# A change to a kernel

A Trainium2 kernel in Tile for eight cores. Each change is traced through the code before it is run; then its result is given, and at the end why.

## The inputs

From the reference program:

~~~python
kernel_name = 'mk_flamingo_gated_d1_seqx_r4_ce8df3'
~~~

The reference program's inputs, by name, type and shape, before any split over the cores:

~~~text
x: bfloat16 [4, 512, 512]
ctx_1024: bfloat16 [4, 512, 256]
g_xattn: bfloat16 [1]
g_ffn: bfloat16 [1]
L0_xattn_in_proj_w: bfloat16 [512, 256]
L0_xattn_conv_w: bfloat16 [512, 4]
L0_xattn_conv_b: bfloat16 [512]
L0_xattn_x_proj_w: bfloat16 [48, 512]
L0_xattn_dt_proj_w: bfloat16 [512, 16]
L0_xattn_dt_proj_b: bfloat16 [512]
L0_xattn_A_log: bfloat16 [512, 16]
L0_xattn_D: bfloat16 [512]
L0_ffn_gate_w: bfloat16 [16, 512]
L0_ffn_w13: bfloat16 [16, 704, 512]
L0_ffn_w2: bfloat16 [16, 512, 352]
L0_ffn_sw13: bfloat16 [1408, 512]
L0_ffn_sw2: bfloat16 [512, 704]
~~~

## The kernel

This version passes the check below.

~~~python
from concourse import mybir
import concourse.bass as bass
from concourse.masks import make_identity
from concourse.replica_groups import get_cc_xor_peer_info
F32 = mybir.dt.float32
BF = mybir.dt.bfloat16
I32 = mybir.dt.int32
ALU = mybir.AluOpType
AF = mybir.ActivationFunctionType
ET = mybir.EngineType
B2 = ("core_a", "core_b")
L = 128
NU = 4
CL = 256
NCH = 2
G = 4
BY_DMA = (8, 0, 1, 2, 3, 4, 5, 6)
BY_PE = (7,)
ORDER = BY_DMA + BY_PE
def input_shard_spec():
    return {
        "x": (B2, None, None),
        "ctx_1024": (B2, None, None),
        "L0_xattn_dt_proj_w": ("hbm", None),
        "L0_xattn_dt_proj_b": ("hbm",),
        "L0_xattn_A_log": ("hbm", None),
        "L0_xattn_D": ("hbm",),
        "L0_ffn_w13": ("hbm", None, None),
        "L0_ffn_w2": ("hbm", None, None),
        "L0_ffn_sw2": (None, "hbm"),
    }
def kernel(tc, ins, outs):
    nc = tc.nc
    out = outs[0]
    pid = nc.partition_id()
    half = pid % 2
    own = half * 256
    oth = 256 - own
    sides = (own, oth)
    x = ins["x"]
    ctx = ins["ctx_1024"]
    w13 = ins["L0_ffn_w13"]
    w2 = ins["L0_ffn_w2"]
    sw13 = ins["L0_ffn_sw13"]
    sw2 = ins["L0_ffn_sw2"]
    inw = ins["L0_xattn_in_proj_w"]
    cwd = ins["L0_xattn_conv_w"]
    cbd = ins["L0_xattn_conv_b"]
    xpd = ins["L0_xattn_x_proj_w"]
    gw = ins["L0_ffn_gate_w"]
    ALL = [list(range(8))]
    def bcast(ap, shape):
        return ap.broadcast_to(shape)
    with tc.sbuf_pool(name="const", bufs=1) as cp, tc.sbuf_pool(name="work", bufs=2) as wp, tc.tile_pool(name="dram", bufs=1, space=bass.MemoryType.DRAM) as dp, tc.psum_pool(name="ps", bufs=1) as pb, tc.manual_schedule(engines={ET.PE, ET.DVE, ET.Activation, ET.Pool, ET.SP}):
        pro_cm = tc.sbuf_pool(name="pro", bufs=1)
        pro = pro_cm.__enter__()
        def s1tile(shape, dt):
            return pb.tile(shape, dt, name="s1", tag="s1", bufs=2)
        def gutile(shape, dt):
            return pb.tile(shape, dt, name="gu", tag="gu", bufs=4)
        identf = pro.tile([128, 128], F32, name="identf")
        make_identity(nc, identf[:])
        ident = cp.tile([128, 128], BF, name="ident")
        nc.vector.tensor_copy(ident[:], identf[:])
        warm = pro.tile([128, 1], F32, name="warm")
        nc.scalar.activation(warm[:], identf[:, 0:1], AF.Tanh)
        cn = pro.tile([128, 4, 256], BF, name="cn")
        wn = pro.tile([128, 4, 256], BF, name="wn")
        cw = pro.tile([128, 4, 4], BF, name="cw")
        cbr = cp.tile([1, 2, 256], BF, name="cbr")
        xpn = pro.tile([48, 2, 256], BF, name="xpn")
        dtn = pro.tile([128, 2, 16], BF, name="dtn")
        dtT = cp.tile([17, 256], BF, name="dtT")
        Al = pro.tile([128, 2, 16], BF, name="Al")
        Dv = pro.tile([128, 2, 1], BF, name="Dv")
        gx = pro.tile([128, 2], BF, name="gx")
        xe = pro.tile([128, 2, 512], BF, name="xe")
        xtok = cp.tile([128, 4, 512], BF, name="xtok")
        gn = pro.tile([16, 512], BF, name="gn")
        nc.sync.dma_start(out=cn[:], in_=ctx[0, :, :].rearrange("(a p) d -> p a d", p=128))
        for i, o in enumerate(sides):
            nc.sync.dma_start(out=wn[:, 2 * i:2 * i + 2, :], in_=inw[bass.ds(o, 256), :].rearrange("(a p) d -> p a d", p=128))
        for i, o in enumerate(sides):
            nc.gpsimd.dma_start(out=cw[:, 2 * i:2 * i + 2, :], in_=cwd[bass.ds(o, 256), :].rearrange("(a p) d -> p a d", p=128))
        for i, o in enumerate(sides):
            nc.gpsimd.dma_start(out=cbr[:, i, :], in_=cbd[bass.ds(o, 256)].rearrange("(o e) -> o e", o=1))
        for i, o in enumerate(sides):
            nc.gpsimd.dma_start(out=xpn[:, i, :], in_=xpd[:, bass.ds(o, 256)])
        nc.sync.dma_start(out=xe[:], in_=x[0, bass.ds(own, 256), :].rearrange("(a p) l -> p a l", p=128))
        nc.sync.dma_start(out=dtn[:], in_=ins["L0_xattn_dt_proj_w"][:, :].rearrange("(a p) r -> p a r", p=128))
        nc.sync.dma_start(out=Al[:], in_=ins["L0_xattn_A_log"][:, :].rearrange("(a p) r -> p a r", p=128))
        nc.sync.dma_start(out=dtT[16:17, :], in_=ins["L0_xattn_dt_proj_b"][:].rearrange("(o e) -> o e", o=1))
        nc.gpsimd.dma_start(out=gx[:, 0:1], in_=ins["g_xattn"][:].rearrange("(o e) -> o e", o=1).broadcast_to([128, 1]))
        nc.gpsimd.dma_start(out=gx[:, 1:2], in_=ins["g_ffn"][:].rearrange("(o e) -> o e", o=1).broadcast_to([128, 1]))
        nc.gpsimd.dma_start(out=Dv[:], in_=ins["L0_xattn_D"][:].rearrange("(a p o) -> p a o", p=128, o=1))
        W13 = [cp.tile([128, 4, 704], BF, name=f"w13_{e}") for e in range(9)]
        W2 = [cp.tile([128, 3, 512], BF, name=f"w2_{e}") for e in range(9)]
        def load_expert(e):
            if e < 8:
                nc.sync.dma_start_transpose(out=W13[e][:], in_=w13[e, :, :])
                s2 = w2[e, :, :]
            else:
                for i in range(2):
                    nc.sync.dma_start_transpose(out=W13[e][:, :, 352 * i:352 * i + 352], in_=sw13[bass.ds(half * 352 + 704 * i, 352), :])
                s2 = sw2[:, :]
            nc.sync.dma_start_transpose(out=W2[e][:, 0:2, :], in_=s2[:, 0:256])
            nc.sync.dma_start_transpose(out=W2[e][:, 2, :], in_=s2[:, 224:352])
        nc.gpsimd.dma_start(out=xtok[:], in_=x[0, :, :].rearrange("(a p) l -> p a l", p=128))
        nc.gpsimd.dma_start(out=gn[0:8, :], in_=gw[bass.ds(half * 8, 8), :])
        nc.gpsimd.dma_start(out=gn[8:16, :], in_=gw[bass.ds(8 - half * 8, 8), :])
        ones = cp.tile([128, 128], BF, name="ones")
        nc.vector.memset(ones[:], 1.0)
        onr = cp.tile([1, 256], BF, name="onr")
        nc.vector.memset(onr[:], 1.0)
        dta = cp.tile([17, 512], BF, name="dta")
        nc.vector.memset(dta[:], 1.0)
        xs = cp.tile([128, 4, 515], BF, name="xs")
        nc.vector.memset(xs[:, :, 0:3], 0.0)
        diag = cp.tile([128, 16, 128], BF, name="diag")
        diagD = cp.tile([128, 2, 128], BF, name="diagD")
        tg = cp.tile([128, 2], F32, name="tg")
        An = cp.tile([128, 2, 16], F32, name="An")
        hT = cp.tile([128, 2, 4, 128], BF, name="hT")
        hTf = hT[:].rearrange("p k a b -> p k (a b)")
        WT = cp.tile([128, 2, 4, 128], BF, name="WT")
        xpT = cp.tile([128, 4, 48], BF, name="xpT")
        gT = cp.tile([128, 4, 16], BF, name="gT")
        U = cp.tile([128, 4, 512], BF, name="U")
        sz = cp.tile([128, 2, 512], BF, name="sz")
        delta = cp.tile([128, 2, 512], F32, name="delta")
        du = cp.tile([128, 2, 512], BF, name="du")
        hlast = cp.tile([128, 2, 16], BF, name="hlast")
        dAs = cp.tile([128, 4, G, CL], F32, name="dAs")
        fa = dAs[:].rearrange("p a g l -> p (a g l)").bitcast(BF).rearrange("p (u r f) -> p u r f", r=8, u=2)
        bcd = dp.tile([NCH, 32, CL], BF, name="bcd")
        yfs = [cp.tile([128, 2, 2, 256], BF, name=f"yf{c}") for c in range(NCH)]
        def ident_b(n):
            return ident[:].rearrange("p (o b) -> p o b", o=1).broadcast_to([128, n, 128])
        def ln_stats_ops(srcs, res, pool):
            n = len(srcs)
            mv = pool.tile([128, n, 2], F32, name="mv")
            sts = [pool.tile([128, 6], F32, name=f"st{i}") for i in range(n)]
            ve = pool.tile([128, n], F32, name="rq_ve")
            hv = pool.tile([128, n], F32, name="rq_hv")
            sh = pool.tile([128, n], I32, name="rq_sh")
            y = pool.tile([128, n], F32, name="rq_y")
            a = pool.tile([128, n], F32, name="rq_a")
            ops = []
            for i in range(n):
                ops.append(lambda i=i: nc.vector.bn_stats(sts[i][:], srcs[i]))
            for i in range(n):
                ops.append(lambda i=i: nc.vector.bn_aggr(mv[:, i, :], sts[i][:]))
            ops.append(lambda: nc.vector.tensor_scalar(ve[:], mv[:, :, 1], 1e-5, None, ALU.add))
            ops.append(lambda: nc.vector.tensor_scalar(sh[:], ve[:].bitcast(I32), 1, None, ALU.arith_shift_right))
            ops.append(lambda: nc.vector.tensor_scalar(hv[:], ve[:], -0.5, None, ALU.mult))
            ops.append(lambda: nc.vector.tensor_scalar(y[:].bitcast(I32), sh[:], -1.0, 1597463007.0, ALU.mult, ALU.add))
            for _ in range(2):
                ops.append(lambda: nc.vector.tensor_tensor(a[:], y[:], y[:], ALU.mult))
                ops.append(lambda: nc.vector.tensor_tensor(a[:], a[:], hv[:], ALU.mult))
                ops.append(lambda: nc.vector.scalar_tensor_tensor(y[:], a[:], 1.5, y[:], ALU.add, ALU.mult))
            res.append((mv, y))
            return ops
        BC = {}
        ready = set()
        bcs = {}
        fill = []
        def pop_fill(k=1):
            for _ in range(k):
                if fill:
                    fill.pop(0)()
        def bc_dma(c, g):
            BCt = wp.tile([128, 2, G, CL], BF, name="BC", bufs=4)
            nc.gpsimd.dma_start(out=BCt[:].rearrange("p s n l -> p s (n l)"), in_=bcd[c, :, :].rearrange("(o s n) l -> o s (n l)", o=1, s=2)[:, :, G * CL * g:G * CL * (g + 1)].broadcast_to([128, 2, G * CL]))
            BC[c, g] = BCt
        def bc_pe(c, g):
            BCt = wp.tile([128, 2, G, CL], BF, name="BC", bufs=4)
            for sd in range(2):
                for q in range(2):
                    p = gutile([128, 2, CL], F32)
                    for j in range(2):
                        row = 16 * sd + g * G + 2 * q + j
                        nc.tensor.matmul(p[:, j, :], ident[0:32, row:row + 1].broadcast_to([32, 128]), bcs[c][:], start=True, stop=True)
                    nc.vector.tensor_copy(BCt[:, sd, 2 * q:2 * q + 2, :], p[:])
            BC[c, g] = BCt
        def pre(cs, n, gs, slow):
            for q in range(0, 4, gs):
                p1 = gutile([128, gs, n], F32)
                for j in range(gs):
                    for k in range(2):
                        nc.tensor.matmul(p1[:, j, :], WT[:, k, q + j, :], hTf[:, k, cs:cs + n], start=(k == 0), stop=(k == 1))
                nc.scalar.activation(xs[:, q:q + gs, 3 + cs:3 + cs + n], p1[:], AF.Copy)
                yield
                p2 = gutile([128, gs, n], F32)
                for j in range(gs):
                    eb = q + j
                    nc.tensor.matmul(p2[:, j, :], cbr[:, eb // 2, 128 * (eb % 2):128 * (eb % 2) + 128], onr[:, 0:n], start=True, stop=False)
                    for k in range(4):
                        nc.tensor.matmul(p2[:, j, :], diag[:, 4 * eb + k, :], xs[:, eb, cs + k:cs + k + n], start=False, stop=(k == 3))
                th = wp.tile([128, gs, n], F32, name="th", bufs=1)
                nc.scalar.activation(th[:], p2[:], AF.Tanh, scale=0.5)
                yield
                if slow:
                    yield
                nc.vector.scalar_tensor_tensor(U[:, q:q + gs, cs:cs + n], th[:], 1.0, p2[:], ALU.add, ALU.mult)
            yield
            p4 = gutile([16, n], F32)
            for eb in range(4):
                nc.tensor.matmul(p4[:], xpT[:, eb, 0:16], U[:, eb, cs:cs + n], start=(eb == 0), stop=(eb == 3))
            p3 = gutile([32, n], F32)
            for eb in range(4):
                nc.tensor.matmul(p3[:], xpT[:, eb, 16:48], U[:, eb, cs:cs + n], start=(eb == 0), stop=(eb == 3))
            nc.scalar.activation(dta[0:16, cs:cs + n], p4[:], AF.Copy)
            bc = wp.tile([32, n], BF, name="bc")
            nc.scalar.activation(bc[:], p3[:], AF.Copy)
            bcs[cs // CL] = bc
            p5 = gutile([128, 2, n], F32)
            for eb in range(2):
                nc.tensor.matmul(p5[:, eb, :], dtT[:, 128 * eb:128 * eb + 128], dta[:, cs:cs + n], start=True, stop=True)
            nc.gpsimd.dma_start(out=bcd[cs // CL, :, :], in_=bc[:])
            yield
            t = wp.tile([128, 2, n], F32, name="sp", bufs=1)
            nc.scalar.activation(t[:], p5[:], AF.Abs)
            nc.scalar.activation(t[:], t[:], AF.Exp, scale=-1.0)
            nc.scalar.activation(t[:], t[:], AF.Ln, bias=1.0)
            yield
            if slow:
                yield
            nc.vector.scalar_tensor_tensor(delta[:, :, cs:cs + n], p5[:], 0.0, t[:], ALU.max, ALU.add)
            nc.vector.scalar_tensor_tensor(du[:, :, cs:cs + n], delta[:, :, cs:cs + n], 0.5, U[:, 0:2, cs:cs + n], ALU.mult, ALU.mult)
            ready.add(cs // CL)
            yield
        def exps(s, hf):
            c, g, eb = s // 8, s % 8 // 2, s % 2
            for j in range(2 * hf, 2 * hf + 2):
                n = g * G + j
                nc.scalar.activation(dAs[:, s % 4, j, :], delta[:, eb, c * CL:c * CL + CL], AF.Exp, scale=An[:, eb, n:n + 1])
        def send_pair(cc, sem, dst, src):
            for arm in tc.SwitchCoreId([ET.Pool], n=128):
                r = arm.logical % 8
                for dx in (0, 1):
                    pi = get_cc_xor_peer_info(arm.logical, dx, node_id_4=arm.node_id_4)
                    ms = [e for e in range(16) if pi.peer_dma_mask >> e & 1]
                    take = ms[0:8] if dx == 0 else ms[-8:]
                    mask = sum(1 << e for e in take)
                    cc.remote_dma(dst[:, r % 2], src[:], remote_sem=sem, pid=pi.peer_pid, routing_id=pi.peer_routing_id, dma_engine_mask=mask)
        def scans():
            pend = []
            yp = {}
            st = {}
            def flush(keep=0):
                while len(pend) > keep:
                    c, eb, hc, last = pend.pop(0)
                    for j in range(2):
                        nc.tensor.matmul(yp[c][:, eb, :], ident[:], hc[:, j, :], start=False, stop=(last and j == 1), skip_group_check=True)
            def gate(c):
                cs = c * CL
                st["cm"] = tc.collective(replica_groups=ALL, shared_outs=[yfs[c][:]], sems=1, alternate_barrier_sems=True)
                st["cc"] = st["cm"].__enter__()
                st["yg"] = wp.tile([128, 2, CL], BF, name="yg", bufs=1)
                nc.vector.scalar_tensor_tensor(st["yg"][:], yp[c][:], tg[:, 0:1], sz[:, :, cs:cs + CL], ALU.mult, ALU.mult)
            def turn(c):
                pt = s1tile([128, 2, 2, 128], BF)
                for tb in range(2):
                    for eb in range(2):
                        nc.tensor.transpose(pt[:, tb, eb, :], st["yg"][:, eb, 128 * tb:128 * tb + 128], ident[:])
                st["ys"] = wp.tile([128, 2, 256], BF, name="ys", bufs=1)
                nc.scalar.activation(st["ys"][:].rearrange("p t (a b) -> p t a b", a=2), pt[:], AF.Copy)
            def close(c):
                st["cc"].wait_inc(st["cc"].sems[0], 16, acquire=[yfs[c][:]])
                st["cm"].__exit__(None, None, None)
            for s in range(8 * NCH):
                c, g, eb = s // 8, s % 8 // 2, s % 2
                cs = c * CL
                db = wp.tile([128, G, CL], BF, name="db")
                h = wp.tile([128, G, CL], BF, name="h", bufs=3)
                for hf in range(2):
                    hx = 2 * (s % 8) + hf
                    if s + 2 < 8 * NCH and (s + 2) // 8 in ready:
                        exps(s + 2, hf)
                    elif s + 2 < 8 * NCH:
                        late.append((s + 2, hf))
                    if hf == 0:
                        nc.vector.tensor_tensor(db[:], du[:, eb:eb + 1, cs:cs + CL].broadcast_to([128, G, CL]), BC[c, g][:, 0, :, :], ALU.mult)
                    if c > 0 and hx == 2:
                        close(c - 1)
                    for j in range(2 * hf, 2 * hf + 2):
                        n = g * G + j
                        init = 0.0 if c == 0 else hlast[:, eb, n:n + 1]
                        nc.vector.tensor_tensor_scan(h[:, j, :], dAs[:, s % 4, j, :], db[:, j, :], init, ALU.mult, ALU.add)
                        pop_fill(5)
                    hc = wp.tile([128, 2, CL], BF, name="hc", bufs=4)
                    (nc.vector if hx >= 14 else nc.gpsimd).tensor_tensor(hc[:], h[:, 2 * hf:2 * hf + 2, :], BC[c, g][:, 1, 2 * hf:2 * hf + 2, :], ALU.mult)
                    if hf == 1 and c + 1 < NCH:
                        nc.gpsimd.tensor_copy(hlast[:, eb, g * G:g * G + G], h[:, :, CL - 1])
                    if hf == 1 and eb == 1 and c + 1 < NCH:
                        want.append((c + 1, g))
                    pend.append((c, eb, hc, hx == 15))
                    if hx == 0:
                        yp[c] = pb.tile([128, 2, CL], F32, name="yp")
                        for e2 in range(2):
                            nc.tensor.matmul(yp[c][:, e2, :], diagD[:, e2, :], U[:, e2, cs:cs + CL], start=(e2 == 0), stop=False, skip_group_check=True)
                    elif hx == 15:
                        flush()
                        gate(c)
                        turn(c)
                        send_pair(st["cc"], st["cc"].sems[0], yfs[c], st["ys"])
                    else:
                        flush(2)
                    yield
            yield
            yield
            close(NCH - 1)
        want = []
        late = []
        def moe(u, mp):
            yf = yfs[u // 2]
            x1 = mp.tile([128, 512], F32, name="x1", bufs=1)
            hn = mp.tile([128, 512], BF, name="hn")
            res = []
            ops = ln_stats_ops([x1[:]], res, mp)
            (mv, rs), = res
            fill.append(lambda: nc.vector.tensor_tensor(x1[:].rearrange("p (a b) -> p a b", a=2), yf[:, :, u % 2, :], xtok[:, u, :].rearrange("p (a b) -> p a b", a=2), ALU.add))
            fill.extend(ops)
            fill.append(lambda: nc.vector.tensor_scalar(hn[:], x1[:], mv[:, 0, 0:1], rs[:], ALU.subtract, ALU.mult))
            yield
            pop_fill(99)
            pt = s1tile([128, 4, 128], BF)
            for k in range(4):
                nc.tensor.transpose(pt[:, k, :], hn[:, 128 * k:128 * k + 128], ident[:])
            hT2 = mp.tile([128, 4, L], BF, name="hT2")
            nc.scalar.activation(hT2[:], pt[:], AF.Copy)
            xh = mp.tile([128, 512], F32, name="xh")
            nc.scalar.activation(xh[:], x1[:], AF.Copy, scale=0.5)
            yield
            pl = s1tile([128, 16], F32)
            for k in range(4):
                nc.tensor.matmul(pl[:], hT2[:, k, :], gT[:, k, :], start=(k == 0), stop=(k == 3))
            t8 = mp.tile([128, 8], F32, name="t8")
            nm = mp.tile([128, 1], F32, name="nm")
            ex = mp.tile([128, 16], F32, name="ex")
            Z = mp.tile([128, 1], F32, name="Z")
            nc.vector.max(t8[:], pl[:])
            nc.vector.tensor_scalar(nm[:], t8[:, 0:1], -1.0, None, ALU.mult)
            nc.scalar.activation(ex[:], pl[:], AF.Exp, bias=nm[:], accum_out=Z[:])
            yield
            me = mp.tile([128, 16], F32, name="me")
            S = mp.tile([128, 1], F32, name="S")
            rd = mp.tile([128, 1], F32, name="rd")
            cm = mp.tile([128, 8], BF, name="cm")
            dg = mp.tile([128, 8, 128], BF, name="dg", bufs=1)
            fill.append(lambda: nc.vector.scalar_tensor_tensor(me[:], pl[:], t8[:, 5:6], ex[:], ALU.is_ge, ALU.mult, accum_out=S[:]))
            fill.append(lambda: nc.vector.scalar_tensor_tensor(rd[:], Z[:], 1e-20, S[:], ALU.mult, ALU.add))
            fill.append(lambda: nc.vector.reciprocal(rd[:], rd[:]))
            fill.append(lambda: nc.vector.tensor_scalar(cm[:], me[:, 0:8], rd[:], None, ALU.mult))
            fill.append(lambda: nc.vector.tensor_tensor(dg[:], ident_b(8), cm[:].rearrange("p (a o) -> p a o", o=1).broadcast_to([128, 8, 128]), ALU.mult))
            yield
            cbc = mp.tile([128, 8, L], BF, name="cbc")
            def spread():
                pop_fill(99)
                for q in range(2):
                    pc = s1tile([128, 4, 128], F32)
                    nc.tensor.matmul(pc[:], ones[:], dg[:, 4 * q:4 * q + 4, :], start=True, stop=True)
                    nc.scalar.activation(cbc[:, 4 * q:4 * q + 4, :], pc[:], AF.Copy)
            state = {}
            def third(idx):
                e = ORDER[idx]
                if idx == 0:
                    state["acc"] = pb.tile([128, 512], F32, name="acc")
                act = state.pop(("act", idx))
                for k in range(3):
                    nc.tensor.matmul(state["acc"][:], act[:, k, :], W2[e][:, k, :], start=(idx == 0 and k == 0), stop=(idx == 8 and k == 2))
            def second(idx):
                sg, uc = state.pop(("su", idx))
                act = mp.tile([128, 3, L], BF, name="act")
                nc.vector.tensor_tensor(act[:], sg[:], uc[:], ALU.mult)
                state["act", idx] = act
            for idx, e in enumerate(ORDER):
                pu = gutile([128, 3, L], F32)
                pg = gutile([128, 3, L], F32)
                for t, base in ((pu, 352), (pg, 0)):
                    for m, i0 in enumerate((0, 128, 224)):
                        for k in range(4):
                            nc.tensor.matmul(t[:, m, :], W13[e][:, k, base + i0:base + i0 + 128], hT2[:, k, :], start=(k == 0), stop=(k == 3))
                us = mp.tile([128, 3, L], BF, name="us")
                nc.scalar.activation(us[:], pu[:], AF.Copy)
                th = mp.tile([128, 3, L], BF, name="tht")
                nc.scalar.activation(th[:], pg[:], AF.Tanh, scale=0.5)
                if e < 8:
                    uc = mp.tile([128, 3, L], BF, name="uc", bufs=3)
                    nc.gpsimd.tensor_tensor(uc[:], us[:], cbc[:, e:e + 1, :].broadcast_to([128, 3, L]), ALU.mult)
                else:
                    uc = us
                if idx >= 1:
                    second(idx - 1)
                if idx >= 2:
                    third(idx - 2)
                if idx == 0:
                    spread()
                yield
                sg = mp.tile([128, 3, L], BF, name="s")
                nc.vector.scalar_tensor_tensor(sg[:], th[:], 1.0, pg[:], ALU.add, ALU.mult)
                state["su", idx] = (sg, uc)
                yield
            second(8)
            third(7)
            yield
            third(8)
            part = mp.tile([128, 512], BF, name="part", bufs=3)
            nc.vector.scalar_tensor_tensor(part[:], state["acc"][:], tg[:, 1:2], xh[:], ALU.mult, ALU.add)
            parts[u] = part
        parts = {}
        def pe_experts(mp):
            def load13(e):
                a = mp.tile([128, 6, 512], BF, name="nat13", bufs=1)
                nc.gpsimd.dma_start(out=a[:, 0:5, :], in_=w13[e, 0:640, :].rearrange("(a p) h -> p a h", p=128))
                nc.gpsimd.dma_start(out=a[0:64, 5, :], in_=w13[e, 640:704, :])
                return a
            def load2(e):
                b = mp.tile([128, 4, 352], BF, name="nat2", bufs=1)
                nc.gpsimd.dma_start(out=b[:], in_=w2[e, :, :].rearrange("(a p) i -> p a i", p=128))
                return b
            a = load13(BY_PE[0])
            b = load2(BY_PE[0])
            yield
            for i, e in enumerate(BY_PE):
                for q in range(3):
                    w = 256 if q < 2 else 192
                    p = s1tile([128, 4, w], BF)
                    for j in range(2):
                        m = 128 if 2 * q + j < 5 else 64
                        for k in range(4):
                            nc.tensor.transpose(p[:, k, 128 * j:128 * j + m], a[0:m, 2 * q + j, 128 * k:128 * k + 128], ident[0:m, 0:m])
                    nc.scalar.activation(W13[e][:, :, 256 * q:256 * q + w], p[:], AF.Copy)
                    if q == 2 and i + 1 < len(BY_PE):
                        a = load13(BY_PE[i + 1])
                    yield
                for q, blocks in enumerate(((0, 128), (224,))):
                    p = s1tile([128, len(blocks), 4, 128], BF)
                    for j, i0 in enumerate(blocks):
                        for k in range(4):
                            nc.tensor.transpose(p[:, j, k, :], b[:, k, i0:i0 + 128], ident[:])
                    nc.scalar.activation(W2[e][:, 2 * q:2 * q + len(blocks), :].rearrange("p a (k b) -> p a k b", k=4), p[:], AF.Copy)
                    if q == 1 and i + 1 < len(BY_PE):
                        b = load2(BY_PE[i + 1])
                    if q == 1:
                        nc.gpsimd.memset(W2[e][0:32, 2, :], 0.0)
                    yield
        fin = []
        def final_send(us, slot):
            cm = tc.collective(replica_groups=ALL, shared_outs=[fa[:, slot + i] for i in range(len(us))], sems=len(us), alternate_barrier_sems=True)
            cc = cm.__enter__()
            for arm in tc.SwitchCoreId([ET.Pool], n=128):
                r = arm.logical % 8
                pi = get_cc_xor_peer_info(arm.logical, r, node_id_4=arm.node_id_4)
                for i, u in enumerate(us):
                    cc.remote_dma(fa[:, slot + i, r], parts[u][:], remote_sem=cc.sems[i], pid=pi.peer_pid, routing_id=pi.peer_routing_id, dma_engine_mask=pi.peer_dma_mask)
            fin.append((cm, cc, us, slot))
        def final_store(mp):
            cm, cc, us, slot = fin.pop()
            for arm in tc.SwitchCoreId([ET.Pool], n=128):
                r = arm.logical % 8
                base = arm.logical - r
                if r == 0:
                    total = sum(get_cc_xor_peer_info(base + q, q, node_id_4=arm.node_id_4).peer_dma_mask.bit_count() for q in range(8))
                    for i in range(len(us)):
                        cc.wait_inc(cc.sems[i], total, acquire=[fa[:, slot + i]])
            cm.__exit__(None, None, None)
            for i, u in enumerate(us):
                fo = mp.tile([128, 4, 512], BF, name="fo", bufs=1)
                pv = fa[:, slot + i].rearrange("p (b h) f -> p b h f", h=2)
                for q in range(2):
                    nc.vector.tensor_tensor(fo[:, 2 * q:2 * q + 2, :], pv[:, 2 * q:2 * q + 2, 0, :], pv[:, 2 * q:2 * q + 2, 1, :], ALU.add)
                    nc.sync.dma_start(out=out[2 * q:2 * q + 2, u * L:u * L + L, :].rearrange("b p f -> p b f"), in_=fo[:, 2 * q:2 * q + 2, :])
        for e in BY_DMA:
            load_expert(e)
        for k in range(2):
            t = gutile([128, 4, 128], BF)
            for lb in range(4):
                nc.tensor.transpose(t[:, lb, :], cn[:, lb, 128 * k:128 * k + 128], ident[:])
            if k == 0:
                nc.vector.tensor_copy(hT[:, k, :, :], t[:])
            else:
                nc.scalar.activation(hT[:, k, :, :], t[:], AF.Copy)
        for k in range(2):
            t = gutile([128, 4, 128], BF)
            for eb in range(4):
                nc.tensor.transpose(t[:, eb, :], wn[:, eb, 128 * k:128 * k + 128], ident[:])
            if k == 0:
                nc.vector.tensor_copy(WT[:, k, :, :], t[:])
            else:
                nc.scalar.activation(WT[:, k, :, :], t[:], AF.Copy)
        for eb in range(4):
            nc.vector.tensor_tensor(diag[:, 4 * eb:4 * eb + 4, :], ident_b(4), cw[:, eb, :].rearrange("p (k o) -> p k o", o=1).broadcast_to([128, 4, 128]), ALU.mult)
        pA = pre(0, 256, 2, False)
        next(pA)
        t = s1tile([128, 4, 48], BF)
        for k in range(4):
            nc.tensor.transpose(t[:, k, :], xpn[:, k // 2, 128 * (k % 2):128 * (k % 2) + 128], ident[0:48, 0:48])
        nc.vector.tensor_scalar(xpT[:], t[:], 0.5, None, ALU.mult)
        t = s1tile([16, 2, 128], BF)
        for k in range(2):
            nc.tensor.transpose(t[:, k, :], dtn[:, k, :], ident[:])
        nc.vector.tensor_copy(dtT[0:16, :].rearrange("p (a b) -> p a b", a=2), t[:])
        nc.scalar.activation(An[:], Al[:], AF.Exp)
        nc.vector.tensor_scalar(An[:], An[:], -1.0, None, ALU.mult)
        next(pA)
        next(pA)
        next(pA)
        nc.scalar.activation(tg[:], gx[:], AF.Tanh)
        next(pA)
        res = []
        for op in ln_stats_ops([xe[:, 0, :], xe[:, 1, :]], res, pro):
            op()
        next(pA)
        for g in range(1, 4):
            bc_dma(0, g)
        pB = pre(256, 256, 2, True)
        next(pA)
        bc_pe(0, 0)
        (mvz, rsz), = res
        zs = []
        for eb in range(2):
            z = pro.tile([128, 512], F32, name="z", bufs=2)
            nc.vector.tensor_scalar(z[:], xe[:, eb, :], mvz[:, eb, 0:1], rsz[:, eb:eb + 1], ALU.subtract, ALU.mult)
            zs.append(z)
        next(pA)
        exps(0, 0)
        exps(0, 1)
        exps(1, 0)
        exps(1, 1)
        Dvf = pro.tile([128, 2], F32, name="Dvf")
        nc.vector.tensor_scalar(Dvf[:], Dv[:, :, 0], 0.5, None, ALU.mult)
        for eb in range(2):
            nc.vector.tensor_scalar(diagD[:, eb, :], ident[:], Dvf[:, eb:eb + 1], None, ALU.mult)
        ths = []
        S = scans()
        dups = list(BY_DMA)
        def clear_dup():
            nc.gpsimd.memset(W2[dups.pop(0)][0:32, 2, :], 0.0)
        def catch_up():
            keep = []
            for s, hf in late:
                if s // 8 in ready:
                    exps(s, hf)
                else:
                    keep.append((s, hf))
            late[:] = keep
        nc.vector.tensor_scalar(tg[:], tg[:], 0.5, None, ALU.mult)
        t = s1tile([128, 4, 16], BF)
        for k in range(4):
            nc.tensor.transpose(t[:, k, :], gn[:, 128 * k:128 * k + 128], ident[0:16, 0:16])
        nc.scalar.activation(gT[:], t[:], AF.Copy)
        for i in range(8):
            if i == 1:
                for eb in range(2):
                    th = pro.tile([128, 512], BF, name="thz", bufs=2)
                    nc.scalar.activation(th[:], zs[eb][:], AF.Tanh, scale=0.5)
                    ths.append(th)
            if i == 4:
                for eb in range(2):
                    nc.vector.scalar_tensor_tensor(sz[:, eb, :], ths[eb][:], 1.0, zs[eb][:], ALU.add, ALU.mult)
            next(pB, None)
            if i in (2, 3, 4, 5, 7):
                clear_dup()
            next(S)
            catch_up()
        pro_cm.__exit__(None, None, None)
        with tc.sbuf_pool(name="moew", bufs=2) as mp:
            heads = {}
            T = pe_experts(mp)
            next(T)
            for i in range(8):
                next(pB, None)
                if i >= 4 and want:
                    bc_dma(*want.pop(0))
                if i >= 3:
                    next(T, None)
                if i in (1, 3, 6):
                    clear_dup()
                next(S)
                catch_up()
            for i in range(6):
                if want:
                    bc_dma(*want.pop(0))
                next(S)
                if i == 1:
                    next(S)
                    heads[0] = moe(0, mp)
                    next(heads[0])
                if i >= 3:
                    next(heads[0])
            alive = True
            clear = [0, 1, 2, 3]
            for u in range(NU):
                for idx in range(9):
                    if idx > 0 or u == 0:
                        next(heads[u])
                    if idx == 0 and u > 0:
                        next(heads[u - 1], None)
                    if u + 1 < NU:
                        if idx == 3:
                            heads[u + 1] = moe(u + 1, mp)
                            next(heads[u + 1])
                        if idx in (5, 6, 7):
                            next(heads[u + 1])
                        if not alive:
                            pop_fill(6)
                    next(T, None)
                    if idx < 4:
                        next(T, None)
                    catch_up()
                    if alive:
                        alive = next(S, "end") != "end"
                    if not alive and clear:
                        q = clear.pop()
                        nc.scalar.activation(dAs[:, q], dAs[:, q], AF.Copy, scale=0.0)
                    next(heads[u])
                    if u == 2 and idx == 1:
                        final_send((0, 1), 0)
                    if (u, idx) in ((2, 5), (3, 6)):
                        final_store(mp)
                    if u == 3 and idx == 1:
                        final_send((2,), 0)
                if u + 1 < NU:
                    next(heads[u + 1])
                next(heads[u])
            next(heads[NU - 1], None)
            final_send((3,), 1)
            final_store(mp)
~~~

## The check

Each version is built for the chip and then run in the instruction-level simulator with its race detector on. The run must end, and the outputs must be finite and agree with the reference within bounds. A version can fail by a data race, a semaphore race, a deadlock, NaN or inf, wrong values, a read of memory that it has not written, or a refusal by the build. The simulator fills memory that was never written with NaN and refuses most reads of bytes that still belong to an earlier tile. Tile gives a tile its slot at its first write; tiles of one tag take their slots in the order in which the code first writes them, while other ready work may be reordered; a deadlock over slots is found when the kernel is built.

## Change 1, to the kernel above

~~~diff
--- before.py
+++ after.py
@@ -281,7 +281,7 @@
                         late.append((s + 2, hf))
                     if hf == 0:
                         nc.vector.tensor_tensor(db[:], du[:, eb:eb + 1, cs:cs + CL].broadcast_to([128, G, CL]), BC[c, g][:, 0, :, :], ALU.mult)
-                    if c > 0 and hx == 2:
+                    if c > 0 and hx == 1:
                         close(c - 1)
                     for j in range(2 * hf, 2 * hf + 2):
                         n = g * G + j
@@ -299,7 +299,7 @@
                         yp[c] = pb.tile([128, 2, CL], F32, name="yp")
                         for e2 in range(2):
                             nc.tensor.matmul(yp[c][:, e2, :], diagD[:, e2, :], U[:, e2, cs:cs + CL], start=(e2 == 0), stop=False, skip_group_check=True)
-                    elif hx == 15:
+                    elif hx == 15 and c + 1 < NCH:
                         flush()
                         gate(c)
                         turn(c)
@@ -307,6 +307,13 @@
                     else:
                         flush(2)
                     yield
+            flush()
+            yield
+            gate(NCH - 1)
+            yield
+            turn(NCH - 1)
+            yield
+            send_pair(st["cc"], st["cc"].sems[0], yfs[NCH - 1], st["ys"])
             yield
             yield
             close(NCH - 1)
@@ -471,6 +478,11 @@
                 for q in range(2):
                     nc.vector.tensor_tensor(fo[:, 2 * q:2 * q + 2, :], pv[:, 2 * q:2 * q + 2, 0, :], pv[:, 2 * q:2 * q + 2, 1, :], ALU.add)
                     nc.sync.dma_start(out=out[2 * q:2 * q + 2, u * L:u * L + L, :].rearrange("b p f -> p b f"), in_=fo[:, 2 * q:2 * q + 2, :])
+        def keep_warm(k):
+            t = s1tile([128, 4, 128], F32)
+            for _ in range(k):
+                nc.tensor.matmul(t[:], ident[:], ident_b(4), start=True, stop=True)
+        keep_warm(4)
         for e in BY_DMA:
             load_expert(e)
         for k in range(2):
@@ -481,6 +493,7 @@
                 nc.vector.tensor_copy(hT[:, k, :, :], t[:])
             else:
                 nc.scalar.activation(hT[:, k, :, :], t[:], AF.Copy)
+        keep_warm(1)
         for k in range(2):
             t = gutile([128, 4, 128], BF)
             for eb in range(4):
@@ -489,10 +502,12 @@
                 nc.vector.tensor_copy(WT[:, k, :, :], t[:])
             else:
                 nc.scalar.activation(WT[:, k, :, :], t[:], AF.Copy)
+        keep_warm(2)
         for eb in range(4):
             nc.vector.tensor_tensor(diag[:, 4 * eb:4 * eb + 4, :], ident_b(4), cw[:, eb, :].rearrange("p (k o) -> p k o", o=1).broadcast_to([128, 4, 128]), ALU.mult)
         pA = pre(0, 256, 2, False)
         next(pA)
+        keep_warm(2)
         t = s1tile([128, 4, 48], BF)
         for k in range(4):
             nc.tensor.transpose(t[:, k, :], xpn[:, k // 2, 128 * (k % 2):128 * (k % 2) + 128], ident[0:48, 0:48])
@@ -508,6 +523,11 @@
         next(pA)
         nc.scalar.activation(tg[:], gx[:], AF.Tanh)
         next(pA)
+        Dvf = pro.tile([128, 2], F32, name="Dvf")
+        nc.vector.tensor_scalar(Dvf[:], Dv[:, :, 0], 0.5, None, ALU.mult)
+        for eb in range(2):
+            nc.vector.tensor_scalar(diagD[:, eb, :], ident[:], Dvf[:, eb:eb + 1], None, ALU.mult)
+        nc.vector.tensor_scalar(tg[:], tg[:], 0.5, None, ALU.mult)
         res = []
         for op in ln_stats_ops([xe[:, 0, :], xe[:, 1, :]], res, pro):
             op()
@@ -519,19 +539,11 @@
         bc_pe(0, 0)
         (mvz, rsz), = res
         zs = []
-        for eb in range(2):
-            z = pro.tile([128, 512], F32, name="z", bufs=2)
-            nc.vector.tensor_scalar(z[:], xe[:, eb, :], mvz[:, eb, 0:1], rsz[:, eb:eb + 1], ALU.subtract, ALU.mult)
-            zs.append(z)
         next(pA)
         exps(0, 0)
         exps(0, 1)
         exps(1, 0)
         exps(1, 1)
-        Dvf = pro.tile([128, 2], F32, name="Dvf")
-        nc.vector.tensor_scalar(Dvf[:], Dv[:, :, 0], 0.5, None, ALU.mult)
-        for eb in range(2):
-            nc.vector.tensor_scalar(diagD[:, eb, :], ident[:], Dvf[:, eb:eb + 1], None, ALU.mult)
         ths = []
         S = scans()
         dups = list(BY_DMA)
@@ -545,7 +557,6 @@
                 else:
                     keep.append((s, hf))
             late[:] = keep
-        nc.vector.tensor_scalar(tg[:], tg[:], 0.5, None, ALU.mult)
         t = s1tile([128, 4, 16], BF)
         for k in range(4):
             nc.tensor.transpose(t[:, k, :], gn[:, 128 * k:128 * k + 128], ident[0:16, 0:16])
@@ -553,10 +564,15 @@
         for i in range(8):
             if i == 1:
                 for eb in range(2):
+                    z = pro.tile([128, 512], F32, name="z", bufs=2)
+                    nc.vector.tensor_scalar(z[:], xe[:, eb, :], mvz[:, eb, 0:1], rsz[:, eb:eb + 1], ALU.subtract, ALU.mult)
+                    zs.append(z)
+            if i == 2:
+                for eb in range(2):
                     th = pro.tile([128, 512], BF, name="thz", bufs=2)
                     nc.scalar.activation(th[:], zs[eb][:], AF.Tanh, scale=0.5)
                     ths.append(th)
-            if i == 4:
+            if i == 5:
                 for eb in range(2):
                     nc.vector.scalar_tensor_tensor(sz[:, eb, :], ths[eb][:], 1.0, zs[eb][:], ALU.add, ALU.mult)
             next(pB, None)
@@ -579,42 +595,57 @@
                     clear_dup()
                 next(S)
                 catch_up()
-            for i in range(6):
+            for i in range(2):
                 if want:
                     bc_dma(*want.pop(0))
                 next(S)
-                if i == 1:
-                    next(S)
-                    heads[0] = moe(0, mp)
-                    next(heads[0])
-                if i >= 3:
-                    next(heads[0])
+            heads[0] = moe(0, mp)
+            next(heads[0])
+            pop_fill(99)
+            next(heads[0])
+            if want:
+                bc_dma(*want.pop(0))
+            next(S)
+            next(heads[0])
+            next(heads[0])
             alive = True
+            left = {}
             clear = [0, 1, 2, 3]
+            def scan_step():
+                running[0] = running[0] and next(S, "end") != "end"
+            def head_step(u):
+                if u not in heads:
+                    heads[u] = moe(u, mp)
+                    left[u] = 4
+                if left[u]:
+                    left[u] -= 1
+                    next(heads[u])
+            running = [True]
             for u in range(NU):
                 for idx in range(9):
                     if idx > 0 or u == 0:
                         next(heads[u])
                     if idx == 0 and u > 0:
                         next(heads[u - 1], None)
+                    alive = running[0]
                     if u + 1 < NU:
-                        if idx == 3:
-                            heads[u + 1] = moe(u + 1, mp)
-                            next(heads[u + 1])
-                        if idx in (5, 6, 7):
-                            next(heads[u + 1])
+                        if idx >= 3 and (u != 1 or not alive):
+                            head_step(u + 1)
                         if not alive:
                             pop_fill(6)
+                    if want:
+                        bc_dma(*want.pop(0))
                     next(T, None)
                     if idx < 4:
                         next(T, None)
                     catch_up()
-                    if alive:
-                        alive = next(S, "end") != "end"
-                    if not alive and clear:
+                    scan_step()
+                    if not running[0] and clear:
                         q = clear.pop()
                         nc.scalar.activation(dAs[:, q], dAs[:, q], AF.Copy, scale=0.0)
                     next(heads[u])
+                    if u == 1 and idx >= 4:
+                        scan_step()
                     if u == 2 and idx == 1:
                         final_send((0, 1), 0)
                     if (u, idx) in ((2, 5), (3, 6)):
@@ -622,6 +653,8 @@
                     if u == 3 and idx == 1:
                         final_send((2,), 0)
                 if u + 1 < NU:
+                    while left.get(u + 1, 4):
+                        head_step(u + 1)
                     next(heads[u + 1])
                 next(heads[u])
             next(heads[NU - 1], None)
~~~

### Trace

1. The hunks in order.
 - `close(c - 1)` moves from hx 2 to hx 1: Pool wait on `cc.sems[0]`, buffer `yfs[0]`.
 - The `hx == 15` arm gains `and c + 1 < NCH`; for the last chunk flush, gate, turn and send follow the loop with yields between them: `yp`, `yg`, `ys`, tag `s1`, `yfs[1]`.
 - `keep_warm` is added, called with 4, 1, 2, 2: tag `s1`, reads `ident`.
 - `Dvf`, `diagD` and the halving of `tg` move earlier; `z` moves into i == 1, `thz` to i == 2, `sz` to i == 5.
 - The six-trip loop becomes two trips plus straight lines: `want`, `fill`, `heads[0]`.
 - The main loop gets `scan_step`, `head_step`, `left`, `running`: scan pacing, `clear` of `dAs`, start of `moe(1..3)`.

2. Can `close(0)` at hx 1 break a read of `yfs[0]`? The loop of 8 gives hx 0–7 of chunk 0 and the next 8 give hx 8–15, whose last trip runs gate, turn and send. The two new trips give hx 0 and 1 of chunk 1, so `close(0)` is traced in the second. Only then is `moe(0)` created, and its first fill item reads `yf[:, :, u % 2, :]`. `pop_fill(99)` follows. The wait with `acquire=[yfs[c][:]]` precedes the read. The count is still 16: two sends with 8 engines each, `ms[0:8]` and `ms[-8:]`.

3. Could the earlier wait form a cycle? Before it on Pool lie the send, `bc_dma(1,3)` and the hc of hx 0. The send needs `ys`, made from `yg`, made from `yp[0]`, all traced earlier. A peer's send has the same predecessors. DVE may stall at x1 until the wait ends, but nothing ahead of the wait needs a later DVE instruction. No cycle appears.

4. `BC` for chunk 1: `want` gets (1,0), (1,1), (1,2), (1,3) at hx 3, 7, 11, 15. Trips i = 4, 5, 6 of the second loop pop the first three, and trip 0 of the new two-trip loop pops (1,3). Its first reader is hx 12 of chunk 1. The later `if want` calls find an empty list, since no append occurs for c = 1. All four tiles are written before use.

5. `moe(0)` needs four nexts before the expert part. The changed lines give: one (fill), two (hT2, xh), then hx 2, then three (pl, ex) and four (fill of me to dg). `next(heads[0])` at u = 0, idx 0 is the expert trip 0, whose `spread()` pops the five items. Trip 0 has e = 8, so `uc = us` and `cbc` is not read before `spread()` writes it.

6. Scan pacing. Steps used before the main loop: hx 0, 1, 2. For u = 0, idx 0–8 give hx 3–11. For u = 1, idx 0–3 give hx 12–15. At idx 4 the first `scan_step` does `flush()`, the second does `gate(1)`; at idx 5, `turn(1)` then `send_pair`; at idx 6, the spare yield, then `close(1)` and the end. `running[0]` is false from idx 7 on.

7. Does hx 15 of the last chunk lose its stop? It now takes `flush(2)`. `pend` holds three entries, one is issued, and the last carries `hx == 15` as its flag. The plain `flush()` then issues the other two with `stop=(last and j == 1)` at the end. `hc` has 4 slots and at most three wait, so no slot is short. `gate(1)` reads `yp[1]` after the stop.

8. `moe(2)` reads `yfs[1]`. Is it started too soon? `idx >= 3 and (u != 1 or not alive)`, with `alive = running[0]` at the trip's start, is first true at idx 7. There `head_step(2)` appends 14 items (1 + 12 + 1) and `pop_fill(6)` issues x1 and five more, after `close(1)` of idx 6. At idx 8 the second next pops the rest. `left[2]` is then 2, and the `while` takes two more steps. `next(heads[u + 1])` is then expert trip 0 with `spread()`. The four-step count agrees with the generator's four yields.

9. `moe(1)`: created at u = 0, idx 3, steps at idx 3, 4, 5, 6; it reads `yfs[0]`, closed long before. `moe(3)`: u = 2, idx 3–6, with `left[3]` at 0 by the end. x1 has one slot: `moe(1)`'s write follows the xh of `moe(0)`, `moe(2)`'s follows the xh of `moe(1)`. xh has two slots: `moe(2)` writes at u = 1, idx 8, after part(0) at u = 1, idx 0. hT2 of `moe(0)` was last read in u = 0, idx 8. No slot waits on a later-traced reader.

10. Tag `s1` with two slots: `pl` must live until the `me` item. For `moe(1)`, `pl` comes at idx 5, `me` is appended at idx 6 and popped by that trip's scan step (two pops of 5). No s1 tile is first written between. `turn(1)` at u = 1, idx 5 meets no open `pl`, as `moe(2)` has not begun. For `moe(2)`, `pl` and `me` are followed by `spread()`, which pops before its first `pc`. No deadlock on s1.

11. `fa` is a view of `dAs`. Is every quarter cleared before `final_send((0, 1), 0)`? `clear` pops 3 at u = 1 idx 7, 2 at idx 8, 1 at u = 2 idx 0, and 0 at u = 2 idx 1. In that last trip the clear precedes `next(heads[u])` and the send. `dAs` is last read by the scans of hx 15 at u = 1, idx 3. The four clears just fit. The collective of `yfs[1]` closed at u = 1 idx 6, so it does not overlap the final one.

12. Instructions now sit between `gate(1)`'s enter and its send: the expert work of `moe(1)`, including Pool's uc. None touch `yfs[1]`, `yg` or `ys`. `yg(1)` follows the transposes of `turn(0)`, and `ys(1)` follows the closed first send. Collective order is still c0, c1, then the final ones, so the alternating barrier semaphores see the same sequence.

13. `keep_warm`: `[128, 4, 128]` F32 is 2048 bytes, one bank, the size `spread` already takes under s1. PSUM stays at 2 + 4 + 1 + 1 = 8 banks. The operands are bf16 from SBUF, 128 rows, N = 512, the limit the Trainium skill gives for one matmul. `ident` is written by `nc.vector.tensor_copy` beforehand, and `ident_b` is defined above the call. The tile is never read; is the next tile in that slot safe? Every s1 tile is first written by PE, and the Trainium skill says matmuls complete in program order. Each start=True write overwrites. The transposes that follow in those slots never accumulate, so leftover identity values reach no result.

14. Moved setup. `Dvf` reads `Dv`, loaded on Pool earlier, and `diagD` reads `ident`; both precede hx 0. `tg` is halved after its Tanh, once, as the old line is removed. `next(pA)` is still called 8 times for 8 yields, so `ready` holds 0 before the `exps`. `z` is written at i = 1, `thz` at i = 2, `sz` at i = 5; `gate(0)` reads `sz` at hx 15, in the later loop. `mvz`, `rsz`, `xe` live in `pro`, exited after that loop. SBUF tile sizes and pool counts are unchanged.

15. Tails: part(1) is traced at u = 2, idx 0, before the final send at idx 1, and stores at (2, 5) and (3, 6) are unaffected. `acc` of each u is first written at idx 2, after the previous part at idx 0.

16. Weighing: the riskiest new access is `moe(2)`'s x1 read of `yfs[1]`, closed by `alive = running[0]` with `(u != 1 or not alive)`, which places it after `close(1)`. The next is the last quarter of `dAs`, cleared in the very trip of the send but ahead of it. What remains open is only the builder's view of an unread PSUM tile and of a collective held open across other work, on which nothing printed objects. The forecast is a pass.

Verdict before the run: it passes the check (chance of passing: 86 in 100).

### Result

The version passed the check.

## Why change 1 passed

A near version read memory that it had not written, or went out of bounds:

~~~text
concourse.bass_interp.WorkerFailure: Worker process crashed during simulation: 1 (exit code 1), 2 (exit code 1), 3 (exit code 1), 4 (exit code 1), 5 (exit code 1), 6 (exit code 1), 7 (exit code 1), 8 (exit code 1)
Worker 1 raised RuntimeError: Attempt to read data for sbuf tensor yf1_200 (id: 59) accessed memory that's uninitialized
(The other workers' errors are in this exception's `raised`, and on stderr.)
~~~

From that version to this one:

~~~diff
--- before.py
+++ after.py
@@ -610,5 +610,16 @@
             next(heads[0])
             alive = True
+            left = {}
             clear = [0, 1, 2, 3]
+            def scan_step():
+                running[0] = running[0] and next(S, "end") != "end"
+            def head_step(u):
+                if u not in heads:
+                    heads[u] = moe(u, mp)
+                    left[u] = 4
+                if left[u]:
+                    left[u] -= 1
+                    next(heads[u])
+            running = [True]
             for u in range(NU):
                 for idx in range(9):
@@ -617,10 +628,8 @@
                     if idx == 0 and u > 0:
                         next(heads[u - 1], None)
+                    alive = running[0]
                     if u + 1 < NU:
-                        if idx == 3:
-                            heads[u + 1] = moe(u + 1, mp)
-                            next(heads[u + 1])
-                        if idx in (5, 6, 7):
-                            next(heads[u + 1])
+                        if idx >= 3 and (u != 1 or not alive):
+                            head_step(u + 1)
                         if not alive:
                             pop_fill(6)
@@ -631,10 +640,11 @@
                         next(T, None)
                     catch_up()
-                    if alive:
-                        alive = next(S, "end") != "end"
-                    if not alive and clear:
+                    scan_step()
+                    if not running[0] and clear:
                         q = clear.pop()
                         nc.scalar.activation(dAs[:, q], dAs[:, q], AF.Copy, scale=0.0)
                     next(heads[u])
+                    if u == 1 and idx >= 4:
+                        scan_step()
                     if u == 2 and idx == 1:
                         final_send((0, 1), 0)
@@ -644,4 +654,6 @@
                         final_send((2,), 0)
                 if u + 1 < NU:
+                    while left.get(u + 1, 4):
+                        head_step(u + 1)
                     next(heads[u + 1])
                 next(heads[u])
~~~

The likeliest break was `moe(2)` reading `yfs[1]` too soon. By default `wait_inc` executes nothing; it makes later accesses of the `acquire=` buffers wait for the count. So x1's read must be traced after `close(1)`.

Here it is. At u = 1 the scans give hx 12–15 in idx 0–3. With two `scan_step` calls per trip, flush and gate come at idx 4, turn and send at idx 5, and the close at idx 6. `if idx >= 3 and (u != 1 or not alive)` first admits `head_step(2)` at idx 7.

The near version made one scan step per trip and created `moe(2)` at `if idx == 3`. Its x1 item entered `fill` there and was popped by `pop_fill(5)` inside hx 15 of that same trip, before gate, send or close of chunk 1 (the close would fall at u = 2, idx 0). Nothing had filled `yf1`, which the message names; the message names no instruction, but the x1 add is the only code that reads `yfs`.

The kernel before the change also used idx 3, but its seven chunk-1 scan steps before the main loop (three here) and its shorter tail put the close at u = 1, idx 2.

On a chip. No chip run of this version is shown, and a pass in the simulator leaves that open.

The trace in hindsight. The forecast was right. Step 8, resting on step 6's pacing, decided it; the near version's failure shows that the delay of `moe(2)` is needed. Step 1's "Pool wait on `cc.sems[0]`" is false: by default `wait_inc` executes nothing and holds no engine. The other counts check: 14 fill items, four head steps, eight `next(pA)`, four clears ending at u = 2, idx 1. The pass settles, for the simulator, step 16's doubts about the unread PSUM tile and the collective held open.

To carry over. When a change spreads a generator's send and close over more steps, recount the trip in which the declaring `wait_inc` is traced, and check that every queued read of its `acquire=` buffer is popped after it.
